# Graph-attention kernel: rework of the dense fallback tiles, early skip of gathers for flagged tiles, and more PSUM banks for the projection

A Trainium2 kernel in raw Bass, reviewed for correctness before it was run.

## The reference

~~~python
import numpy as np
import jax
import jax.numpy as jnp
def _softmax(x, axis=-1):
    return jax.nn.softmax(x, axis=axis)
def _gelu(x):
    return jax.nn.gelu(x, approximate=True)
def _silu(x):
    return jax.nn.silu(x)
def _sigmoid(x):
    return jax.nn.sigmoid(x)
def _layernorm(x, axis=-1, eps=1e-05):
    m = jnp.mean(x, axis=axis, keepdims=True)
    v = jnp.var(x, axis=axis, keepdims=True)
    return (x - m) / jnp.sqrt(v + eps)
def _scatter_add(tgt, idx, src, axis=0):
    return tgt.at[idx].add(src)
def _segment_sum(src, seg, n):
    return jax.ops.segment_sum(src, seg, n)
kernel_name = 'mk_adj_preln_d1_adj_r2_aa505f'
def setup_inputs(seed: int=0):
    np.random.seed(seed)
    _w = jnp.asarray
    def _rec_inputs():
        import jax
        import jax.numpy as jnp
        _gk = jax.random.key(seed)
        x = -0.000929 + 1 * jax.random.normal(jax.random.fold_in(_gk, 1), (8192, 128), jnp.float32)
        _w = (1.0 + jnp.arange(8192, dtype=jnp.float32)) ** (-0.5)
        _w = _w / _w.mean()
        _pij = jnp.clip(0.000488281 * _w[:, None] * _w[None, :], 0.0, 1.0)
        _a = jax.random.uniform(jax.random.fold_in(_gk, 2), (8192, 8192)) < _pij
        adj = _a.astype(jnp.int32)
        return (x, adj)
    x, adj = _rec_inputs()
    def _L0_gnn_setup():
        import jax, jax.numpy as jnp
        import numpy as np
        N = 4096
        IN = 128
        OUT = 128
        THR = 0.0001
        ALPHA = 0.2
        NEG = -1000000000.0
        key = jax.random.key(seed)
        k1, k2, k3, k4 = jax.random.split(key, 4)
        inp = jax.random.normal(k1, (N, IN), jnp.float32)
        W = jax.random.normal(k2, (IN, OUT), jnp.float32) * (1.414 * np.sqrt(2.0 / (IN + OUT)))
        a = jax.random.normal(k3, (2 * OUT, 1), jnp.float32) * (1.414 * np.sqrt(2.0 / (2 * OUT + 1)))
        adj = jax.random.randint(k4, (N, N), 0, 2, jnp.int32)
        return {'input': inp, 'W': W, 'a': a, 'adj': adj, 'M': N}
    _L0_gnn_all = _L0_gnn_setup()
    _L0_gnn_in = {k: v for k, v in _L0_gnn_all.items() if k in ('W', 'a')}
    del _L0_gnn_all
    return {'x': x, 'adj': adj, 'L0_gnn_W': _L0_gnn_in['W'], 'L0_gnn_a': _L0_gnn_in['a']}
def reference(x, adj, L0_gnn_W, L0_gnn_a):
    import jax
    import jax.numpy as jnp
    def _L0_gnn_ref(input, W, a, adj, M):
        import jax, jax.numpy as jnp
        import numpy as np
        N = 4096
        IN = 128
        OUT = 128
        THR = 0.0001
        ALPHA = 0.2
        NEG = -1000000000.0
        h = input @ W
        a_src = a[:OUT, 0]
        a_dst = a[OUT:, 0]
        e = jax.nn.leaky_relu((h[:M] @ a_src)[:, None] + (h @ a_dst)[None, :], negative_slope=ALPHA)
        valid = (adj[:M] > 0) & (h.sum(axis=1) != 0)[None, :]
        att = jax.nn.softmax(jnp.where(valid, e, NEG), axis=1)
        att = jnp.where(valid, att, 0.0)
        L = valid.sum(axis=1).astype(h.dtype)
        top = att.max(axis=1)
        attention = jnp.where(att >= THR, att, 0.0) * L[:, None]
        attention = jnp.where((top > THR)[:, None], attention, 0.0)
        h_prime = attention @ h
        return jax.nn.elu(h[:M] + h_prime)
    h = jnp.maximum(_layernorm(x, axis=-1), 0.0)
    x = x + _L0_gnn_ref(h, L0_gnn_W, L0_gnn_a, adj, 8192)
    return x
_drawn_inputs = setup_inputs
def setup_inputs(seed=0):
    import zlib
    import numpy as np
    out = dict(_drawn_inputs(seed))
    spreads = {}
    factors = {}
    for name, (base, spread) in spreads.items():
        noise = np.random.default_rng([zlib.crc32(name.encode()), seed]).standard_normal(out[name].shape)
        drawn = base * np.exp(spread * noise) if base else spread * noise
        out[name] = jnp.asarray(drawn.astype(out[name].dtype))
    for name, factor in factors.items():
        out[name] = (out[name] * factor).astype(out[name].dtype)
    return out
~~~

## The kernel before

This version passed the check below.

Parts that the change does not touch are left out, as marked.

~~~python
import concourse.bass as bass
from concourse import mybir
from contextlib import ExitStack
FP32 = mybir.dt.float32
BF16 = mybir.dt.bfloat16
I32 = mybir.dt.int32
ALU = mybir.AluOpType
ACT = mybir.ActivationFunctionType
AX = mybir.AxisListType.X
P = 128
LN_EPS = 1e-5
SLOPE = 0.2
THR = 1e-4
BIG = 1e30
F_BIG = 4e28
VALID_ABOVE = -1e28
def gat_kernel(nc, x, adj, w, a, out):
    N, D = x.shape
    NT = N // P
    HALF = N // 2
    GT = 2
    NG = NT // GT
    NB = NG // 2
    CELLS = 1024
    PACK = N // CELLS
    BANK = 512
    SPLIT = 256
    RUN = 16
    SEGS = 4
    KEYS = 2 * SEGS * 8
    SLOTS = 32
    ROW = D + 1
    QT = 4
    NQ = NT // QT
    PT = 2
    NX = 4
    XT = NT // NX
    WIDE = D + 3
    DIAG = 8
    EXP_OFF = (127 + 10) * CELLS
    PEN = 1 << 20
    EXP_MASK = 0x7F800000
    table = nc.dram_tensor("table", (N, ROW), FP32, kind="Internal").ap()
    d_line = nc.dram_tensor("d_line", (N // P, P), FP32, kind="Internal").ap()
# ... lines 45 to 50 left out
    with ctx:
        def sb(name, shape, dt):
            return ctx.enter_context(nc.sbuf_tensor(name, shape, dt))
        def pb(name, shape, dt=FP32):
            return ctx.enter_context(nc.psum_tensor(name, shape, dt))
        def sem(name):
            return ctx.enter_context(nc.semaphore(name))
# ... lines 58 to 61 left out
        G = gbuf[:, 0:2 * GT * SLOTS * ROW].rearrange("p (b i k r) -> p b i k r", b=2, i=GT, k=SLOTS)
# ... lines 63 to 68 left out
        V = sb("V", [P, GT, 2, KEYS], FP32)
# ... lines 70 to 73 left out
        cand = sb("cand", [P, GT, 2, KEYS], FP32)
        rest = sb("rest", [P, GT, KEYS], FP32)
        mx = sb("mx", [P, 4, GT], FP32)
        top = sb("top", [P, GT, SLOTS], FP32)
        pen = sb("pen", [P, 2, GT, SLOTS], FP32)
        idx = sb("idx", [P, 2, GT, SLOTS], I32)
        pens = sb("pens", [P, GT], FP32)
        need = sb("need", [GT, 2], I32)
        xm = sb("xm", [P, GT, SLOTS], FP32)
        e = sb("e", [P, GT, SLOTS], FP32)
        em = sb("em", [P, GT, SLOTS], FP32)
        q = sb("q", [P, GT, SLOTS], FP32)
        att = sb("att", [P, GT, SLOTS], FP32)
        keep = sb("keep", [P, GT, SLOTS], FP32)
# ... lines 88 to 117 left out
        hz = sb("hz", [P, NT], FP32)
        d_ok = sb("d_ok", [P, NT], FP32)
        dT = sb("dT", [NT, P], FP32)
        eps = sb("eps", [P, 1], FP32)
        relT = sb("relT", [P, 2, QT * P], FP32)
        xT_ps = [banks[4], banks[6]]
        h_ps = [banks[5], banks[7]]
        misc = banks[7]
        FQ = 4
        f_adj = adj_ring[:, 0:2, :].rearrange("p h c -> p (h c)").rearrange("p (q c) -> p q c", q=FQ)
        f_z = f_adj.bitcast(FP32)
        f_e = adj_ring[:, 2:4, :].rearrange("p h c -> p (h c)").bitcast(FP32).rearrange("p (q c) -> p q c", q=FQ)
        f_d = mask_ring[:, :, :].rearrange("p r c -> p (r c)").bitcast(FP32).rearrange("p (q c) -> p q c", q=FQ)
# ... lines 131 to 197 left out
        out_ready = sem("out_ready")
        out_stored = [sem(f"out_stored{u}") for u in range(2)]
        flagT_ready = sem("flagT_ready")
        flag_col_ready = sem("flag_col_ready")
        flag_row_ready = sem("flag_row_ready")
        flags_ready = sem("flags_ready")
        f_d_in = sem("f_d_in")
        f_h_in = sem("f_h_in")
        f_in = [sem(f"f_in{c}") for c in range(FQ)]
        f_x_in = sem("f_x_in")
        fchain = sem("fchain")
        f_pen_ready = sem("f_pen_ready")
        f_d_ready = sem("f_d_ready")
# ... lines 211 to 214 left out
        f_y_ready = sem("f_y_ready")
        f_least_ready = sem("f_least_ready")
        f_scale_ready = sem("f_scale_ready")
        f_q_ready = sem("f_q_ready")
        f_w_ready = sem("f_w_ready")
        f_T_ps_ready = sem("f_T_ps_ready")
        f_T_ready = sem("f_T_ready")
        f_T_used = sem("f_T_used")
        f_negy_ready = sem("f_negy_ready")
        f_expy_ready = sem("f_expy_ready")
        f_out_ready = sem("f_out_ready")
        f_stored = sem("f_stored")
        GATHER_STEPS = [(4, 6), (6, 7), (7, 8), (8, 9), (9, 10), (10, 12), (12, 16), (16, 24), (24, SLOTS)]
        DIAG_STEPS = [(DIAG, 12), (12, 16), (16, SLOTS)]
        F_CHUNKS = N // BANK
        F_CHAIN = 8
        F_BLOCK = 9
        assert (NT - 1) % F_BLOCK == 0
        def wait_mask(eng, g, r):
            if r == 0:
                eng.wait_ge(mask0_ready, g + 1)
            else:
                eng.wait_ge(mask_ready, 3 * g + r)
        class Order:
            def __init__(self, eng, s, base=0):
                self.eng, self.s, self.base, self.n = eng, s, base, 0
            def then(self, ins):
                ins.then_inc(self.s, 1)
                self.n += 1
            def settle(self, apart=False):
                self.eng.wait_ge(self.s, self.base + self.n)
                if apart:
                    stand_apart(self.eng)
        CONSTS = PACK + 8
        def stand_apart(eng):
            eng.sem_inc(wait_passed, 1)
        def for_other_flagged(eng, count, work):
            with eng.If(count > 1):
                with eng.Fori(0, (NT - 1) // F_BLOCK) as jb:
                    with eng.If(count > jb * F_BLOCK + 1):
                        with eng.Fori(0, F_BLOCK) as ji:
                            with eng.If(count > jb * F_BLOCK + ji + 1):
                                work(jb * F_BLOCK + ji + 1)
        block = ctx.enter_context(nc.Block())
        @block.sync
        def _(sp):
# ... lines 261 to 268 left out
            for r in range(4):
                sp.dma_start(adj_ring[:, r, :], adj_t[:, r // 2, r % 2, :]).then_inc(adj_in[r], 16)
            def adj_loads(g, last):
                if last:
                    return
                for r in range(4):
                    wait_mask(sp, g, r)
                    sp.dma_start(adj_ring[:, r, :], adj_t[:, GT * (g + 1) + r // 2, r % 2, :]).then_inc(adj_in[r], 16)
                    if isinstance(g, int) and g == 0:
                        sp.wait_ge(rows_ready, r + 1)
                        cs = slice(r * XT, (r + 1) * XT)
                        sp.dma_start(table_t[:, cs, :], ts[:, cs, 0:ROW]).then_inc(table_stored, 16)
            def body(b, ahead, behind, final):
                for u in range(2):
                    g = 2 * b + u
                    if ahead:
                        adj_loads(g, final and u == 1)
                    if isinstance(g, int) and g == 1:
                        sp.wait_ge(dT_ready, 1)
                        sp.dma_start(d_line, dT[:, :]).then_inc(d_stored, 16)
                        sp.wait_ge(table_stored, 16 * NX)
                    if behind:
                        sp.wait_ge(out_ready, g - 2 + 1)
                        sp.dma_start(out_t[:, bass.ds(GT * (g - 2), GT), :], out_sb[:, u, :, :]).then_inc(out_stored[u], 16)
                    own = [(g, u)] if ahead else []
                    if not behind:
                        own = [(0, 0), (1, 1)] if u else []
                    for gg, uu in own:
                        sp.dma_start(x_in[:, uu, :, :], x_t[:, bass.ds(GT * gg, GT), :]).then_inc(xh_in[uu], 16)
                        sp.dma_start(h_in[:, uu, :, :], table_t[:, bass.ds(GT * gg, GT), :]).then_inc(xh_in[uu], 16)
            def f_tile(j):
                t = sp.value_load(f_list[0:1, bass.ds(j, 1)], min_val=0, max_val=NT - 1)
# ... lines 301 to 305 left out
                sp.wait_ge(f_stored, 16 * (j + 1))
                stand_apart(sp)
            body(0, True, False, False)
            with sp.Fori(1, NB - 1) as b:
                body(b, True, True, False)
            body(NB - 1, True, True, True)
            sp.wait_ge(packed_ready, 4 * NG)
            sp.wait_ge(d_stored, 16)
            sp.dma_start(mask_ring[:, :, :].rearrange("p r c -> p (r c)").bitcast(FP32),
                         d_line.rearrange("(o t) p -> o (t p)", o=1).to_broadcast([P, N])).then_inc(f_d_in, 16)
            sp.wait_ge(flags_ready, 1)
            count = sp.value_load(f_count[0:1, 0:1], min_val=0, max_val=NT)
            def f_loads(j):
                t = sp.value_load(f_list[0:1, bass.ds(j, 1)], min_val=0, max_val=NT - 1)
                for c in range(FQ):
                    if not (isinstance(j, int) and j == 0):
                        sp.wait_ge(f_signs_ready, (j - 1) * FQ + c + 1)
                        sp.wait_ge(f_e_ready, (j - 1) * FQ + c + 1)
                    sp.dma_start(f_adj[:, c, :], adj_q[:, t, c, :]).then_inc(f_in[c], 16)
            with sp.If(count > 0):
                f_loads(0)
            sp.wait_ge(agg_ready, NG - 1)
            sp.dma_start(f_h, table_t).then_inc(f_h_in, 16)
            body(NB, False, True, False)
            for u in range(2):
                sp.wait_ge(out_stored[u], 16 * NB)
            with sp.If(count > 0):
                f_tile(0)
            for_other_flagged(sp, count, f_tile)
            sp.wait_ge(f_d_in, 16)
            sp.wait_ge(f_h_in, 16)
        @block.gpsimd
        def _(pool):
# ... lines 339 to 342 left out
            pool.iota(f_order[:, :], pattern=[[-1, NT]], base=NT, channel_multiplier=0,
                      allow_small_or_imprecise_dtypes=True).then_inc(consts, 1)
            pool.memset(f_far[:, :], -VALID_ABOVE).then_inc(consts, 1)
            pool.memset(f_big[:, :], F_BIG).then_inc(consts, 1)
            pool.wait_ge(ident0, 2)
            pool.affine_select(out=ident[:, :], in_=ident[:, :], compare_op=ALU.not_equal, fill=1.0, base=0,
# ... lines 349 to 353 left out
            pool.iota(cell_no[0:2, :].rearrange("p (a c) -> p a c", c=256), pattern=[[0, CELLS // 256], [1, 256]],
                      base=0, channel_multiplier=0, allow_small_or_imprecise_dtypes=True).then_inc(ident0, 1)
            pool.memset(cell_w[0:2, :], 1.0).then_inc(ident0, 1)
            pool.wait_ge(ident0, 4)
            pool.iota(cell_no[0:1, :].rearrange("p (a c) -> p a c", c=256), pattern=[[1, CELLS // 256], [0, 256]],
                      base=0, channel_multiplier=0, allow_small_or_imprecise_dtypes=True).then_inc(consts, 1)
            pool.memset(cell_w[0:1, :], 256.0).then_inc(consts, 1)
            for c in range(NX):
                cs = slice(c * XT, (c + 1) * XT)
                pool.wait_ge(mean_ready, c + 1)
                pool.tensor_tensor(xs[:, cs, :], xs[:, cs, :],
                                   neg_mean[:, cs].unsqueeze(2).to_broadcast([P, XT, D]), ALU.add).then_inc(xc_ready, 1)
            pool.wait_ge(table_stored, 16 * NX)
            def emit(b, ahead, behind):
# ... lines 368 to 395 left out
        def _(act):
# ... lines 397 to 419 left out
            def finish_group(b, g, u, first=False):
# ... lines 421 to 424 left out
                for i in range(GT):
                    left = act.value_load(need[i:i + 1, u:u + 1], min_val=0, max_val=SLOTS * PEN)
                    base = (GT * g + i) * SLOTS
                    def diagonals(k0, k1):
                        for k in range(k0, k1):
# ... lines 430 to 433 left out
                            nc.scalar.activation(diag[:, k % DIAG, :], ident[:, :], ACT.Copy,
                                                 scale=wts[:, i, k:k + 1]).then_inc(diag_ready, 1)
                    diagonals(0, DIAG)
                    for k0, k1 in DIAG_STEPS:
# ... lines 438 to 442 left out
                y = agg[u][:, 0:GT * D].rearrange("p (i d) -> p i d", i=GT)
                nc.scalar.activation(negy[:, :, :], y, ACT.Relu, scale=-1.0).then_inc(negy_ready, 1)
                act.wait_ge(negy_ready, g + 1)
                if not first or u:
                    act.wait_ge(out_ready, g)
                nc.scalar.activation(expy[:, :, :], negy[:, :, :], ACT.Exp, scale=-1.0).then_inc(expy_ready, 1)
            def emit(b, ahead, behind):
                for u in range(2):
# ... lines 451 to 455 left out
            PQ = NQ // NX
# ... lines 457 to 463 left out
            emit(0, True, False)
            emit(1, True, "first")
            with act.Fori(2, NB) as b:
                emit(b, True, True)
            def f_scores(j):
                t = act.value_load(f_list[0:1, bass.ds(j, 1)], min_val=0, max_val=NT - 1)
                for c in range(FQ):
                    act.wait_ge(f_in[c], 16 * (j + 1))
                    if c == 0 and not isinstance(j, int):
                        act.wait_ge(f_T_ps_ready, j * F_CHUNKS)
                    stand_apart(act)
                    nc.scalar.activation(f_e[:, c, :], f_adj[:, c, :], ACT.Relu, scale=-F_BIG,
                                         bias=f_big[:, 0:1]).then_inc(f_pen_ready, 1)
                for c in range(FQ):
                    act.wait_ge(f_d_ready, j * FQ + c + 1)
                    stand_apart(act)
                    nc.scalar.activation(f_z[:, c, :], f_e[:, c, :], ACT.Identity,
                                         bias=s_all[:, bass.ds(t, 1)]).then_inc(f_z_ready, 1)
                act.wait_ge(f_m_ready, j + 1)
                for c in range(FQ):
                    act.wait_ge(f_e_ready, j * FQ + c + 1)
                    nc.scalar.activation(f_e[:, c, :], f_e[:, c, :], ACT.Exp, bias=f_row[:, 0:1],
                                         accum_out=f_sum[:, c:c + 1]).then_inc(f_q_ready, 1)
            def f_sums(j):
                def signs(c):
                    act.wait_ge(f_z_ready, j * FQ + c + 1)
                    if c:
                        act.wait_ge(f_signs_ready, j * FQ + c)
                    nc.scalar.activation(f_sign, f_z[:, c, :], ACT.Sign, bias=f_far[:, 0:1],
                                         accum_out=f_signs[:, c:c + 1]).then_inc(f_signs_ready, 1)
                for c in range(FQ):
                    signs(c)
                for c in range(F_CHUNKS):
                    act.wait_ge(f_T_ps_ready, j * F_CHUNKS + c + 1)
                    if c >= 2:
                        act.wait_ge(f_T_used, j * F_CHUNKS + c - 1)
                    nc.scalar.activation(f_T[:, c % 2, :], banks[c % 2][:, :], ACT.Copy).then_inc(f_T_ready, 1)
                act.wait_ge(f_y_ready, j + 1)
                nc.scalar.activation(negy[:, 0, :], f_y[:, :], ACT.Relu, scale=-1.0).then_inc(f_negy_ready, 1)
                act.wait_ge(f_negy_ready, j + 1)
                nc.scalar.activation(expy[:, 0, :], negy[:, 0, :], ACT.Exp, scale=-1.0).then_inc(f_expy_ready, 1)
            def f_tile(j):
                f_scores(j)
                f_sums(j)
            finish_group(NB, NG - 2, 0)
            act.wait_ge(flags_ready, 1)
            count = act.value_load(f_count[0:1, 0:1], min_val=0, max_val=NT)
            with act.If(count > 0):
                f_scores(0)
            finish_group(NB, NG - 1, 1)
            with act.If(count > 0):
                f_sums(0)
            for_other_flagged(act, count, f_tile)
        @block.vector
        def _(dve):
            v = Order(dve, vchain)
            def means(c):
# ... lines 521 to 523 left out
                v.settle()
                nc.vector.tensor_scalar(neg_mean[:, cs], sums[:, cs], -1.0 / D, None, ALU.mult).then_inc(mean_ready, 1)
            def variances(c):
                dve.wait_ge(sq_ready, c + 1)
                nc.vector.tensor_reduce(sq_sums[:, c * XT:(c + 1) * XT], sq[:, :, :], AX, ALU.add).then_inc(var_ready, 1)
            def rows(c):
                cs = slice(c * XT, (c + 1) * XT)
                dve.wait_ge(std_ready, c + 1)
                nc.vector.reciprocal(rstd[:, cs], std[:, cs]).then_inc(rstd_ready, 1)
                dve.wait_ge(rstd_ready, c + 1)
                for m in range(c * XT // PT, (c + 1) * XT // PT):
                    tiles = slice(m * PT, (m + 1) * PT)
                    dve.wait_ge(h_ps_ready, m + 1)
                    nc.vector.tensor_tensor(ts[:, tiles, :], h_ps[m % 2][:, 0:PT * WIDE].rearrange("p (t r) -> p t r", r=WIDE),
                                            rstd[:, tiles].unsqueeze(2).to_broadcast([P, PT, WIDE]),
                                            ALU.mult).then_inc(h_ready, 1)
                dve.wait_ge(h_ready, (c + 1) * XT // PT)
                v.then(nc.vector.tensor_scalar(hz[:, cs], ts[:, cs, D + 2], 0.0, -BIG, ALU.is_equal, ALU.mult))
                v.then(nc.vector.tensor_copy(s_all[:, cs], ts[:, cs, D + 1]))
                v.settle()
                nc.vector.tensor_tensor(d_ok[:, cs], ts[:, cs, D], hz[:, cs], ALU.add).then_inc(d_ok_ready, 1)
                dve.wait_ge(d_ok_ready, c + 1)
                nc.vector.tensor_copy(ts[:, cs, D], d_ok[:, cs]).then_inc(rows_ready, 1)
            def make_mask(g, r):
                dve.wait_ge(adj_in[r], 16 * (g + 1))
                if not (isinstance(g, int) and g == 0):
                    dve.wait_ge(packed_ready, 4 * (g - 1) + r + 1)
                nc.vector.tensor_scalar(mask_ring[:, r, :], adj_ring[:, r, :], 0, None,
                                        ALU.is_gt).then_inc(mask_ready if r else mask0_ready, 1)
            def take_keys(g, i):
                dve.wait_ge(packed_ready, 4 * g + 2 * i + 2)
                stand_apart(dve)
                for bk in range(2):
                    segs = packed[2 * i + bk][:, :].rearrange("p (a s r) -> p s a r", s=SEGS, r=RUN)
                    for n in range(SEGS):
                        k0 = (bk * SEGS + n) * 8
                        last = nc.vector.max(V[:, i, 0, k0:k0 + 8], segs[:, n, :, :])
                last.then_inc(keys_taken, 1)
            def decode(g, u, o):
                o.settle()
# ... lines 564 to 594 left out
                            o.then(nc.vector.tensor_scalar(mx[:, 3, :], mx[:, 2, :], float(CELLS), None, ALU.is_ge))
                        o.settle(apart=True)
                o.then(nc.vector.tensor_scalar(pen[:, u, :, :], top[:, :, :], float(EXP_OFF), float(PEN), ALU.is_lt, ALU.mult))
                o.then(nc.vector.scalar_tensor_tensor(flag_all[:, bass.ds(GT * g, GT)], top[:, :, SLOTS - 1], float(EXP_OFF),
                                                      mx[:, 3, :], ALU.is_ge, ALU.max))
                o.settle()
                nc.vector.tensor_reduce(pens[:, :], pen[:, u, :, :], AX, ALU.add).then_inc(pens_ready, 1)
                nc.vector.scalar_tensor_tensor(idx[:, u, :, :], top[:, :, :], float(-EXP_OFF), pen[:, u, :, :],
                                               ALU.add, ALU.add).then_inc(idx_ready, 1)
            def scores(b, g, u, o):
                dve.wait_ge(gathered[u], 16 * GT * SLOTS * b)
                o.then(nc.vector.scalar_tensor_tensor(xm[:, :, :], pen[:, u, :, :], -BIG / PEN, G[:, u, :, :, D],
                                                      ALU.mult, ALU.add))
                o.settle()
                o.then(nc.vector.tensor_tensor(att[:, :, :], xm[:, :, :],
                                               s_all[:, bass.ds(GT * g, GT)].unsqueeze(2).to_broadcast([P, GT, SLOTS]),
# ... lines 611 to 620 left out
            def weights(g, u, o):
# ... lines 622 to 632 left out
                nc.vector.tensor_tensor(wts[:, :, :], keep[:, :, :],
                                        r_gain[:, :].unsqueeze(2).to_broadcast([P, GT, SLOTS]), ALU.mult).then_inc(wts_ready, 1)
            def finish(b, g, u, o):
                dve.wait_ge(expy_ready, g + 1)
                dve.wait_ge(xh_in[u], 32 * b)
# ... lines 638 to 642 left out
                nc.vector.scalar_tensor_tensor(out_sb[:, u, :, :], elu1[:, :, :], -1.0, x_in[:, u, :, :],
                                               ALU.add, ALU.add).then_inc(out_ready, 1)
            def emit(b, ahead, behind, o):
                for u in range(2):
# ... lines 647 to 660 left out
                        take_keys(g, 1)
                        decode(g, u, o)
                    if behind:
                        finish(b, g - 2, u, o)
                    if ahead:
                        dve.wait_ge(pensT_ready, g + 1)
                        nc.vector.tensor_reduce(need[:, u:u + 1], pensT, AX, ALU.min).then_inc(need_ready, 1)
                    if not behind and u:
                        dve.wait_ge(dT_ps_ready, 1)
                        nc.vector.tensor_copy(dT[:, :], misc[0:NT, 0:P]).then_inc(dT_ready, 1)
            means(0)
            dve.wait_ge(wT_ps_ready, 1)
            nc.vector.tensor_copy(wT[:, :], misc[:, 0:P]).then_inc(wT_ready, 1)
            means(1)
            dve.wait_ge(wa_ps_ready, 1)
            nc.vector.tensor_copy(w_ext[:, D:WIDE], misc[:, P:P + 3]).then_inc(wa_ready, 1)
            means(2)
            variances(0)
# ... lines 679 to 693 left out
            dve.wait_ge(flagT_ready, 1)
            nc.vector.tensor_reduce(f_flag_c[:, :], small[0:NT, 384:384 + P], AX, ALU.max).then_inc(flag_col_ready, 1)
            dve.wait_ge(flag_row_ready, 1)
            flag_row = small[0:1, 0:NT]
            v.then(nc.vector.tensor_tensor(f_keys[:, :], flag_row, f_order[:, :], ALU.mult))
            v.then(nc.vector.tensor_reduce(f_counted[:, :], flag_row, AX, ALU.add))
            v.settle()
            for k in range(0, NT, 8):
                v.then(nc.vector.max(f_sorted[:, k:k + 8], f_keys[:, :]))
                v.settle()
                if k + 8 < NT:
                    v.then(nc.vector.match_replace(out=f_keys[:, :], in_to_replace=f_sorted[:, k:k + 8],
                                                   in_values=f_keys[:, :], imm_value=0.0))
                    v.settle()
            v.then(nc.vector.tensor_scalar(f_list[:, 0:NT], f_sorted[:, :], -1.0, float(NT), ALU.mult, ALU.add))
            v.settle()
            nc.vector.tensor_copy(f_count[:, :], f_counted[:, :]).then_inc(flags_ready, 1)
            o = Order(dve, vloop, peeled + (NB - 2) * per_body)
            neg_m, z_max, m_slope, m_one, signs, deg, z_sum, inv, gain, least, scale = (
                f_row[:, c:c + 1] for c in range(11))
            def f_scores(j):
                t = dve.value_load(f_list[0:1, bass.ds(j, 1)], min_val=0, max_val=NT - 1)
                o = Order(dve, fchain, j * F_CHAIN)
                for c in range(FQ):
                    dve.wait_ge(f_pen_ready, j * FQ + c + 1)
                    stand_apart(dve)
                    nc.vector.tensor_tensor_reduce(out=f_e[:, c, :], in0=f_d[:, c, :], in1=f_e[:, c, :], scale=1.0,
                                                   scalar=-3e38, op0=ALU.subtract, op1=ALU.max,
                                                   accum_out=f_max[:, c:c + 1]).then_inc(f_d_ready, 1)
                dve.wait_ge(f_d_ready, (j + 1) * FQ)
                o.then(nc.vector.tensor_reduce(z_max, f_max[:, :], AX, ALU.max))
                o.settle()
                o.then(nc.vector.tensor_scalar(m_slope, z_max, s_all[:, bass.ds(t, 1)], -SLOPE, ALU.add, ALU.mult))
                o.then(nc.vector.tensor_scalar(m_one, z_max, s_all[:, bass.ds(t, 1)], -1.0, ALU.add, ALU.mult))
                o.settle()
                nc.vector.tensor_tensor(neg_m, m_slope, m_one, ALU.min).then_inc(f_m_ready, 1)
                for c in range(FQ):
                    dve.wait_ge(f_z_ready, j * FQ + c + 1)
                    nc.vector.scalar_tensor_tensor(f_e[:, c, :], f_z[:, c, :], SLOPE, f_z[:, c, :],
                                                   ALU.mult, ALU.max).then_inc(f_e_ready, 1)
                return o
            def f_weights(j, o):
                dve.wait_ge(f_q_ready, (j + 1) * FQ)
                o.then(nc.vector.tensor_reduce(z_sum, f_sum[:, :], AX, ALU.add))
                o.settle()
                nc.vector.tensor_scalar(least, z_sum, THR, None, ALU.mult).then_inc(f_least_ready, 1)
                dve.wait_ge(f_least_ready, j + 1)
                for c in range(FQ):
                    nc.vector.scalar_tensor_tensor(f_e[:, c, :], f_e[:, c, :], least, f_e[:, c, :],
                                                   ALU.is_ge, ALU.mult).then_inc(f_w_ready, 1)
            def f_finish(j, o):
                t = dve.value_load(f_list[0:1, bass.ds(j, 1)], min_val=0, max_val=NT - 1)
                dve.wait_ge(f_signs_ready, (j + 1) * FQ)
                o.then(nc.vector.tensor_reduce(signs, f_signs[:, :], AX, ALU.add))
                o.then(nc.vector.reciprocal(inv, z_sum))
                o.settle()
                o.then(nc.vector.tensor_scalar(deg, signs, float(N), 0.5, ALU.add, ALU.mult))
                o.settle()
                o.then(nc.vector.scalar_tensor_tensor(gain, inv, THR, deg, ALU.is_gt, ALU.mult))
                o.settle()
                nc.vector.tensor_tensor(scale, gain, inv, ALU.mult).then_inc(f_scale_ready, 1)
                assert o.n == F_CHAIN, o.n
                dve.wait_ge(f_scale_ready, j + 1)
                dve.wait_ge(f_T_used, (j + 1) * F_CHUNKS)
                nc.vector.scalar_tensor_tensor(f_y[:, :], agg[0][:, 0:D], scale,
                                               f_h[:, bass.ds(t, 1), 0:D].rearrange("p t d -> p (t d)"),
                                               ALU.mult, ALU.add).then_inc(f_y_ready, 1)
                dve.wait_ge(f_expy_ready, j + 1)
                dve.wait_ge(f_x_in, 16 * (j + 1))
                nc.vector.scalar_tensor_tensor(elu1[:, 0, :], f_y[:, :], 0.0, expy[:, 0, :],
                                               ALU.max, ALU.add).then_inc(f_out_ready, 1)
                dve.wait_ge(f_out_ready, 2 * j + 1)
                nc.vector.scalar_tensor_tensor(f_out[:, :], elu1[:, 0, :], -1.0, f_x[:, :],
                                               ALU.add, ALU.add).then_inc(f_out_ready, 1)
                dve.wait_ge(f_stored, 16 * (j + 1))
                stand_apart(dve)
            def f_tile(j):
                o = f_scores(j)
                f_weights(j, o)
                f_finish(j, o)
            scores(NB, NG - 2, 0, o)
            weights(NG - 2, 0, o)
            finish(NB, NG - 2, 0, o)
            dve.wait_ge(flags_ready, 1)
            count = dve.value_load(f_count[0:1, 0:1], min_val=0, max_val=NT)
            with dve.If(count > 0):
                dve.wait_ge(f_d_in, 16)
                fo = f_scores(0)
            scores(NB, NG - 1, 1, o)
            weights(NG - 1, 1, o)
            with dve.If(count > 0):
                f_weights(0, fo)
            finish(NB, NG - 1, 1, o)
            with dve.If(count > 0):
                dve.wait_ge(f_h_in, 16)
                f_finish(0, fo)
            for_other_flagged(dve, count, f_tile)
        @block.tensor
        def _(pe):
            pe.wait_ge(consts, CONSTS)
            pe.wait_ge(w_in, 48)
            nc.tensor.transpose(misc[:, 0:P], w_ext[:, 0:D], ident[:, :]).then_inc(wT_ps_ready, 1)
            pe.wait_ge(wT_ready, 1)
            nc.tensor.matmul(misc[:, P:P + 3], wT[:, :], a_sb[:, :], start=True, stop=True).then_inc(wa_ps_ready, 1)
            pe.wait_ge(wa_ready, 1)
            def transposes(n):
# ... lines 800 to 802 left out
                for i in range(QT):
                    last = nc.tensor.transpose(xT_ps[n % 2][:, i * P:(i + 1) * P], xs[:, QT * n + i, :], ident[:, :])
                last.then_inc(xT_ps_ready, 1)
            transposes(0)
            for n in range(NQ):
                if n + 1 < NQ:
                    transposes(n + 1)
                pe.wait_ge(relT_ready, n + 1)
                for m in range(n * QT // PT, (n + 1) * QT // PT):
                    if m >= 2:
                        pe.wait_ge(h_ready, m - 1)
                    for k in range(PT):
                        i = (m * PT + k) % QT
                        last = nc.tensor.matmul(h_ps[m % 2][:, k * WIDE:(k + 1) * WIDE],
                                                relT[:, n % 2, i * P:(i + 1) * P], w_ext[:, :], start=True, stop=True)
                    last.then_inc(h_ps_ready, 1)
            pe.wait_ge(h_ready, NT // PT)
            def pack(g, r, more):
                i, half = divmod(r, 2)
                wait_mask(pe, g, r)
                if half == 0 and more:
                    pe.wait_ge(keys_taken, GT * (g - 1) + i + 1)
                for bk in range(2):
# ... lines 826 to 830 left out
                    for k in range(PACK // 2):
                        last = nc.tensor.matmul(bank, pack_w[:, half * (PACK // 2) + k, :],
                                                of_bank(mask_ring[:, r, k * CELLS:(k + 1) * CELLS]), start=False,
                                                stop=(half == 1 and k == PACK // 2 - 1))
                last.then_inc(packed_ready, 1)
            def weigh(b, g, u, first):
                for i in range(GT):
# ... lines 838 to 856 left out
                    last = nc.tensor.matmul(acc, ident[:, :], h_in[:, u, i, 0:D], start=False, stop=True)
                last.then_inc(agg_ready, 1)
            def emit(b, ahead, behind, first=False):
                for u in range(2):
# ... lines 861 to 866 left out
                    if ahead:
                        pe.wait_ge(pens_ready, g + 1)
                        if behind or u:
                            pe.wait_ge(need_ready, g)
                        nc.tensor.transpose(pensT, pens[:, :], ident[:, :]).then_inc(pensT_ready, 1)
                    if not behind and u:
                        pe.wait_ge(d_ok_ready, NX)
                        nc.tensor.transpose(misc[0:NT, 0:P], d_ok[:, :], ident[:, :]).then_inc(dT_ps_ready, 1)
            emit(0, True, False)
            emit(1, True, True, True)
            with pe.Fori(2, NB) as b:
                emit(b, True, True)
            pe.wait_ge(need_ready, NG)
            nc.tensor.transpose(small[0:NT, 384:384 + P], flag_all[:, :], ident[:, :]).then_inc(flagT_ready, 1)
            pe.wait_ge(flag_col_ready, 1)
            nc.tensor.transpose(small[0:1, 0:NT], f_flag_c[:, :], ident[0:NT, 0:NT]).then_inc(flag_row_ready, 1)
            emit(NB, False, True)
            pe.wait_ge(flags_ready, 1)
            pe.wait_ge(f_h_in, 16)
            pe.wait_ge(out_ready, NG - 1)
            def f_tile(j):
                def f_transposes(c):
                    if c >= 2:
                        pe.wait_ge(f_T_ready, j * F_CHUNKS + c - 1)
                    pe.wait_ge(f_w_ready, j * FQ + c // 4 + 1)
                    for i in range(QT):
                        c0 = (c % 4 * QT + i) * P
                        last = nc.tensor.transpose(banks[c % 2][:, i * P:(i + 1) * P],
                                                   f_e[:, c // 4, c0:c0 + P], ident[:, :])
                    last.then_inc(f_T_ps_ready, 1)
                f_transposes(0)
                for c in range(F_CHUNKS):
                    if c + 1 < F_CHUNKS:
                        f_transposes(c + 1)
                    pe.wait_ge(f_T_ready, j * F_CHUNKS + c + 1)
                    for i in range(QT):
                        last = nc.tensor.matmul(agg[0][:, 0:D], f_T[:, c % 2, i * P:(i + 1) * P],
                                                f_h[:, QT * c + i, 0:D], start=(c == 0 and i == 0),
                                                stop=(c == F_CHUNKS - 1 and i == QT - 1))
                    last.then_inc(f_T_used, 1)
                pe.wait_ge(f_y_ready, j + 1)
                stand_apart(pe)
# ... lines 909 to 912 left out
_INS = ["x", "adj", "L0_gnn_W", "L0_gnn_a"]
_OUTS = [((8192, 128), "float32")]
def kernel(**inputs):
# ... lines 916 to 921 left out
    for name in _INS:
        a = _np.ascontiguousarray(inputs[name])
        arrays[f"in_{name}_dram"] = a
        args.append(nc.dram_tensor(f"in_{name}_dram", a.shape, _mybir.dt.from_np(a.dtype), kind="ExternalInput").ap())
    for i, (shape, dtype) in enumerate(_OUTS):
        dt = _mybir.dt.from_np(_np.dtype(dtype))
        args.append(nc.dram_tensor(f"out_{i}_dram", shape, dt, kind="ExternalOutput").ap())
# ... lines 929 to 932 left out
~~~

## The change

The change shortens the tail of the kernel and the work spent on tiles that the dense fallback recomputes anyway. A tile with a flagged row now reports `need = SLOTS * PEN`, so its optional gathers and diagonals are skipped. In the fallback, VectorE builds three of four penalty chunks and copies every odd transposed chunk out of PSUM, while ScalarE keeps the rest. The `f_d` load, the count and the first eight list entries come earlier, the rest of the list is built later, and the projection rotates over the `packed` banks as well.

~~~diff
--- before.py
+++ after.py
@@ -76,9 +76,11 @@
         mx = sb("mx", [P, 4, GT], FP32)
         top = sb("top", [P, GT, SLOTS], FP32)
         pen = sb("pen", [P, 2, GT, SLOTS], FP32)
         idx = sb("idx", [P, 2, GT, SLOTS], I32)
+        pen_sum = sb("pen_sum", [P, GT], FP32)
         pens = sb("pens", [P, GT], FP32)
+        least = sb("least", [GT, 2], FP32)
         need = sb("need", [GT, 2], I32)
         xm = sb("xm", [P, GT, SLOTS], FP32)
         e = sb("e", [P, GT, SLOTS], FP32)
         em = sb("em", [P, GT, SLOTS], FP32)
@@ -120,9 +122,10 @@
         dT = sb("dT", [NT, P], FP32)
         eps = sb("eps", [P, 1], FP32)
         relT = sb("relT", [P, 2, QT * P], FP32)
         xT_ps = [banks[4], banks[6]]
-        h_ps = [banks[5], banks[7]]
+        h_ps = [banks[5], banks[7], *packed]
+        HB = len(h_ps)
         misc = banks[7]
         FQ = 4
         f_adj = adj_ring[:, 0:2, :].rearrange("p h c -> p (h c)").rearrange("p (q c) -> p q c", q=FQ)
         f_z = f_adj.bitcast(FP32)
@@ -200,8 +203,9 @@
         flagT_ready = sem("flagT_ready")
         flag_col_ready = sem("flag_col_ready")
         flag_row_ready = sem("flag_row_ready")
         flags_ready = sem("flags_ready")
+        list_ready = sem("list_ready")
         f_d_in = sem("f_d_in")
         f_h_in = sem("f_h_in")
         f_in = [sem(f"f_in{c}") for c in range(FQ)]
         f_x_in = sem("f_x_in")
@@ -217,18 +221,19 @@
         f_scale_ready = sem("f_scale_ready")
         f_q_ready = sem("f_q_ready")
         f_w_ready = sem("f_w_ready")
         f_T_ps_ready = sem("f_T_ps_ready")
-        f_T_ready = sem("f_T_ready")
+        f_T_ready = [sem(f"f_T_ready{c}") for c in range(2)]
         f_T_used = sem("f_T_used")
         f_negy_ready = sem("f_negy_ready")
         f_expy_ready = sem("f_expy_ready")
         f_out_ready = sem("f_out_ready")
         f_stored = sem("f_stored")
         GATHER_STEPS = [(4, 6), (6, 7), (7, 8), (8, 9), (9, 10), (10, 12), (12, 16), (16, 24), (24, SLOTS)]
         DIAG_STEPS = [(DIAG, 12), (12, 16), (16, SLOTS)]
         F_CHUNKS = N // BANK
-        F_CHAIN = 8
+        FV = 3
+        F_CHAIN = FV + 8
         F_BLOCK = 9
         assert (NT - 1) % F_BLOCK == 0
         def wait_mask(eng, g, r):
             if r == 0:
@@ -249,8 +254,9 @@
         def stand_apart(eng):
             eng.sem_inc(wait_passed, 1)
         def for_other_flagged(eng, count, work):
             with eng.If(count > 1):
+                eng.wait_ge(list_ready, NT // 8)
                 with eng.Fori(0, (NT - 1) // F_BLOCK) as jb:
                     with eng.If(count > jb * F_BLOCK + 1):
                         with eng.Fori(0, F_BLOCK) as ji:
                             with eng.If(count > jb * F_BLOCK + ji + 1):
@@ -286,8 +292,13 @@
                     if isinstance(g, int) and g == 1:
                         sp.wait_ge(dT_ready, 1)
                         sp.dma_start(d_line, dT[:, :]).then_inc(d_stored, 16)
                         sp.wait_ge(table_stored, 16 * NX)
+                    if final and u == 1:
+                        sp.wait_ge(packed_ready, 4 * NG)
+                        sp.wait_ge(d_stored, 16)
+                        sp.dma_start(mask_ring[:, :, :].rearrange("p r c -> p (r c)").bitcast(FP32),
+                                     d_line.rearrange("(o t) p -> o (t p)", o=1).to_broadcast([P, N])).then_inc(f_d_in, 16)
                     if behind:
                         sp.wait_ge(out_ready, g - 2 + 1)
                         sp.dma_start(out_t[:, bass.ds(GT * (g - 2), GT), :], out_sb[:, u, :, :]).then_inc(out_stored[u], 16)
                     own = [(g, u)] if ahead else []
@@ -308,13 +319,10 @@
             body(0, True, False, False)
             with sp.Fori(1, NB - 1) as b:
                 body(b, True, True, False)
             body(NB - 1, True, True, True)
-            sp.wait_ge(packed_ready, 4 * NG)
-            sp.wait_ge(d_stored, 16)
-            sp.dma_start(mask_ring[:, :, :].rearrange("p r c -> p (r c)").bitcast(FP32),
-                         d_line.rearrange("(o t) p -> o (t p)", o=1).to_broadcast([P, N])).then_inc(f_d_in, 16)
             sp.wait_ge(flags_ready, 1)
+            sp.wait_ge(list_ready, 1)
             count = sp.value_load(f_count[0:1, 0:1], min_val=0, max_val=NT)
             def f_loads(j):
                 t = sp.value_load(f_list[0:1, bass.ds(j, 1)], min_val=0, max_val=NT - 1)
                 for c in range(FQ):
@@ -466,11 +474,11 @@
             with act.Fori(2, NB) as b:
                 emit(b, True, True)
             def f_scores(j):
                 t = act.value_load(f_list[0:1, bass.ds(j, 1)], min_val=0, max_val=NT - 1)
-                for c in range(FQ):
+                for c in range(FV, FQ):
                     act.wait_ge(f_in[c], 16 * (j + 1))
-                    if c == 0 and not isinstance(j, int):
+                    if c == FV and not isinstance(j, int):
                         act.wait_ge(f_T_ps_ready, j * F_CHUNKS)
                     stand_apart(act)
                     nc.scalar.activation(f_e[:, c, :], f_adj[:, c, :], ACT.Relu, scale=-F_BIG,
                                          bias=f_big[:, 0:1]).then_inc(f_pen_ready, 1)
@@ -490,15 +498,15 @@
                     if c:
                         act.wait_ge(f_signs_ready, j * FQ + c)
                     nc.scalar.activation(f_sign, f_z[:, c, :], ACT.Sign, bias=f_far[:, 0:1],
                                          accum_out=f_signs[:, c:c + 1]).then_inc(f_signs_ready, 1)
-                for c in range(FQ):
-                    signs(c)
-                for c in range(F_CHUNKS):
+                for c in range(0, F_CHUNKS, 2):
                     act.wait_ge(f_T_ps_ready, j * F_CHUNKS + c + 1)
-                    if c >= 2:
+                    if c:
                         act.wait_ge(f_T_used, j * F_CHUNKS + c - 1)
-                    nc.scalar.activation(f_T[:, c % 2, :], banks[c % 2][:, :], ACT.Copy).then_inc(f_T_ready, 1)
+                    nc.scalar.activation(f_T[:, 0, :], banks[0][:, :], ACT.Copy).then_inc(f_T_ready[0], 1)
+                    if c // 2 < FQ:
+                        signs(c // 2)
                 act.wait_ge(f_y_ready, j + 1)
                 nc.scalar.activation(negy[:, 0, :], f_y[:, :], ACT.Relu, scale=-1.0).then_inc(f_negy_ready, 1)
                 act.wait_ge(f_negy_ready, j + 1)
                 nc.scalar.activation(expy[:, 0, :], negy[:, 0, :], ACT.Exp, scale=-1.0).then_inc(f_expy_ready, 1)
@@ -506,8 +514,9 @@
                 f_scores(j)
                 f_sums(j)
             finish_group(NB, NG - 2, 0)
             act.wait_ge(flags_ready, 1)
+            act.wait_ge(list_ready, 1)
             count = act.value_load(f_count[0:1, 0:1], min_val=0, max_val=NT)
             with act.If(count > 0):
                 f_scores(0)
             finish_group(NB, NG - 1, 1)
@@ -533,9 +542,9 @@
                 dve.wait_ge(rstd_ready, c + 1)
                 for m in range(c * XT // PT, (c + 1) * XT // PT):
                     tiles = slice(m * PT, (m + 1) * PT)
                     dve.wait_ge(h_ps_ready, m + 1)
-                    nc.vector.tensor_tensor(ts[:, tiles, :], h_ps[m % 2][:, 0:PT * WIDE].rearrange("p (t r) -> p t r", r=WIDE),
+                    nc.vector.tensor_tensor(ts[:, tiles, :], h_ps[m % HB][:, 0:PT * WIDE].rearrange("p (t r) -> p t r", r=WIDE),
                                             rstd[:, tiles].unsqueeze(2).to_broadcast([P, PT, WIDE]),
                                             ALU.mult).then_inc(h_ready, 1)
                 dve.wait_ge(h_ready, (c + 1) * XT // PT)
                 v.then(nc.vector.tensor_scalar(hz[:, cs], ts[:, cs, D + 2], 0.0, -BIG, ALU.is_equal, ALU.mult))
@@ -597,11 +606,14 @@
                 o.then(nc.vector.tensor_scalar(pen[:, u, :, :], top[:, :, :], float(EXP_OFF), float(PEN), ALU.is_lt, ALU.mult))
                 o.then(nc.vector.scalar_tensor_tensor(flag_all[:, bass.ds(GT * g, GT)], top[:, :, SLOTS - 1], float(EXP_OFF),
                                                       mx[:, 3, :], ALU.is_ge, ALU.max))
                 o.settle()
-                nc.vector.tensor_reduce(pens[:, :], pen[:, u, :, :], AX, ALU.add).then_inc(pens_ready, 1)
+                o.then(nc.vector.tensor_reduce(pen_sum[:, :], pen[:, u, :, :], AX, ALU.add))
                 nc.vector.scalar_tensor_tensor(idx[:, u, :, :], top[:, :, :], float(-EXP_OFF), pen[:, u, :, :],
                                                ALU.add, ALU.add).then_inc(idx_ready, 1)
+                o.settle()
+                nc.vector.scalar_tensor_tensor(pens[:, :], flag_all[:, bass.ds(GT * g, GT)], -2.0 * SLOTS * PEN,
+                                               pen_sum[:, :], ALU.mult, ALU.add).then_inc(pens_ready, 1)
             def scores(b, g, u, o):
                 dve.wait_ge(gathered[u], 16 * GT * SLOTS * b)
                 o.then(nc.vector.scalar_tensor_tensor(xm[:, :, :], pen[:, u, :, :], -BIG / PEN, G[:, u, :, :, D],
                                                       ALU.mult, ALU.add))
@@ -663,9 +675,15 @@
                     if behind:
                         finish(b, g - 2, u, o)
                     if ahead:
                         dve.wait_ge(pensT_ready, g + 1)
-                        nc.vector.tensor_reduce(need[:, u:u + 1], pensT, AX, ALU.min).then_inc(need_ready, 1)
+                        o.then(nc.vector.tensor_reduce(least[:, 0:1], pensT, AX, ALU.min))
+                        o.settle()
+                        o.then(nc.vector.tensor_scalar(least[:, 1:2], least[:, 0:1], 0.0, float(SLOTS * PEN),
+                                                       ALU.is_lt, ALU.mult))
+                        o.settle()
+                        nc.vector.tensor_tensor(need[:, u:u + 1], least[:, 0:1], least[:, 1:2],
+                                                ALU.max).then_inc(need_ready, 1)
                     if not behind and u:
                         dve.wait_ge(dT_ps_ready, 1)
                         nc.vector.tensor_copy(dT[:, :], misc[0:NT, 0:P]).then_inc(dT_ready, 1)
             means(0)
@@ -697,27 +715,34 @@
             flag_row = small[0:1, 0:NT]
             v.then(nc.vector.tensor_tensor(f_keys[:, :], flag_row, f_order[:, :], ALU.mult))
             v.then(nc.vector.tensor_reduce(f_counted[:, :], flag_row, AX, ALU.add))
             v.settle()
-            for k in range(0, NT, 8):
-                v.then(nc.vector.max(f_sorted[:, k:k + 8], f_keys[:, :]))
+            def list_tiles(k):
+                ks = slice(k, k + 8)
+                v.then(nc.vector.max(f_sorted[:, ks], f_keys[:, :]))
                 v.settle()
-                if k + 8 < NT:
-                    v.then(nc.vector.match_replace(out=f_keys[:, :], in_to_replace=f_sorted[:, k:k + 8],
-                                                   in_values=f_keys[:, :], imm_value=0.0))
-                    v.settle()
-            v.then(nc.vector.tensor_scalar(f_list[:, 0:NT], f_sorted[:, :], -1.0, float(NT), ALU.mult, ALU.add))
-            v.settle()
+                v.then(nc.vector.match_replace(out=f_keys[:, :], in_to_replace=f_sorted[:, ks],
+                                               in_values=f_keys[:, :], imm_value=0.0))
+                nc.vector.tensor_scalar(f_list[:, ks], f_sorted[:, ks], -1.0, float(NT), ALU.mult,
+                                               ALU.add).then_inc(list_ready, 1)
+                v.settle()
+            list_tiles(0)
             nc.vector.tensor_copy(f_count[:, :], f_counted[:, :]).then_inc(flags_ready, 1)
-            o = Order(dve, vloop, peeled + (NB - 2) * per_body)
-            neg_m, z_max, m_slope, m_one, signs, deg, z_sum, inv, gain, least, scale = (
+            neg_m, z_max, m_slope, m_one, signs, deg, z_sum, inv, gain, bar, scale = (
                 f_row[:, c:c + 1] for c in range(11))
             def f_scores(j):
                 t = dve.value_load(f_list[0:1, bass.ds(j, 1)], min_val=0, max_val=NT - 1)
                 o = Order(dve, fchain, j * F_CHAIN)
                 for c in range(FQ):
-                    dve.wait_ge(f_pen_ready, j * FQ + c + 1)
-                    stand_apart(dve)
+                    if c < FV:
+                        dve.wait_ge(f_in[c], 16 * (j + 1))
+                        if c == 0 and not isinstance(j, int):
+                            dve.wait_ge(f_T_ps_ready, j * F_CHUNKS)
+                        o.then(nc.vector.tensor_scalar(f_e[:, c, :], f_adj[:, c, :], 0, F_BIG, ALU.is_le, ALU.mult))
+                        o.settle(apart=True)
+                    else:
+                        dve.wait_ge(f_pen_ready, j * (FQ - FV) + c - FV + 1)
+                        stand_apart(dve)
                     nc.vector.tensor_tensor_reduce(out=f_e[:, c, :], in0=f_d[:, c, :], in1=f_e[:, c, :], scale=1.0,
                                                    scalar=-3e38, op0=ALU.subtract, op1=ALU.max,
                                                    accum_out=f_max[:, c:c + 1]).then_inc(f_d_ready, 1)
                 dve.wait_ge(f_d_ready, (j + 1) * FQ)
@@ -735,15 +760,20 @@
             def f_weights(j, o):
                 dve.wait_ge(f_q_ready, (j + 1) * FQ)
                 o.then(nc.vector.tensor_reduce(z_sum, f_sum[:, :], AX, ALU.add))
                 o.settle()
-                nc.vector.tensor_scalar(least, z_sum, THR, None, ALU.mult).then_inc(f_least_ready, 1)
+                nc.vector.tensor_scalar(bar, z_sum, THR, None, ALU.mult).then_inc(f_least_ready, 1)
                 dve.wait_ge(f_least_ready, j + 1)
                 for c in range(FQ):
-                    nc.vector.scalar_tensor_tensor(f_e[:, c, :], f_e[:, c, :], least, f_e[:, c, :],
+                    nc.vector.scalar_tensor_tensor(f_e[:, c, :], f_e[:, c, :], bar, f_e[:, c, :],
                                                    ALU.is_ge, ALU.mult).then_inc(f_w_ready, 1)
             def f_finish(j, o):
                 t = dve.value_load(f_list[0:1, bass.ds(j, 1)], min_val=0, max_val=NT - 1)
+                for c in range(1, F_CHUNKS, 2):
+                    dve.wait_ge(f_T_ps_ready, j * F_CHUNKS + c + 1)
+                    if c >= 2:
+                        dve.wait_ge(f_T_used, j * F_CHUNKS + c - 1)
+                    nc.vector.tensor_copy(f_T[:, 1, :], banks[1][:, :]).then_inc(f_T_ready[1], 1)
                 dve.wait_ge(f_signs_ready, (j + 1) * FQ)
                 o.then(nc.vector.tensor_reduce(signs, f_signs[:, :], AX, ALU.add))
                 o.then(nc.vector.reciprocal(inv, z_sum))
                 o.settle()
@@ -770,20 +800,24 @@
             def f_tile(j):
                 o = f_scores(j)
                 f_weights(j, o)
                 f_finish(j, o)
+            o = Order(dve, vloop, peeled + (NB - 2) * per_body)
+            dve.wait_ge(flags_ready, 1)
+            dve.wait_ge(list_ready, 1)
+            count = dve.value_load(f_count[0:1, 0:1], min_val=0, max_val=NT)
             scores(NB, NG - 2, 0, o)
             weights(NG - 2, 0, o)
-            finish(NB, NG - 2, 0, o)
-            dve.wait_ge(flags_ready, 1)
-            count = dve.value_load(f_count[0:1, 0:1], min_val=0, max_val=NT)
             with dve.If(count > 0):
                 dve.wait_ge(f_d_in, 16)
                 fo = f_scores(0)
+            finish(NB, NG - 2, 0, o)
             scores(NB, NG - 1, 1, o)
             weights(NG - 1, 1, o)
             with dve.If(count > 0):
                 f_weights(0, fo)
+            for k in range(8, NT, 8):
+                list_tiles(k)
             finish(NB, NG - 1, 1, o)
             with dve.If(count > 0):
                 dve.wait_ge(f_h_in, 16)
                 f_finish(0, fo)
@@ -808,13 +842,13 @@
                 if n + 1 < NQ:
                     transposes(n + 1)
                 pe.wait_ge(relT_ready, n + 1)
                 for m in range(n * QT // PT, (n + 1) * QT // PT):
-                    if m >= 2:
-                        pe.wait_ge(h_ready, m - 1)
+                    if m >= HB:
+                        pe.wait_ge(h_ready, m - HB + 1)
                     for k in range(PT):
                         i = (m * PT + k) % QT
-                        last = nc.tensor.matmul(h_ps[m % 2][:, k * WIDE:(k + 1) * WIDE],
+                        last = nc.tensor.matmul(h_ps[m % HB][:, k * WIDE:(k + 1) * WIDE],
                                                 relT[:, n % 2, i * P:(i + 1) * P], w_ext[:, :], start=True, stop=True)
                     last.then_inc(h_ps_ready, 1)
             pe.wait_ge(h_ready, NT // PT)
             def pack(g, r, more):
@@ -886,9 +920,9 @@
             pe.wait_ge(out_ready, NG - 1)
             def f_tile(j):
                 def f_transposes(c):
                     if c >= 2:
-                        pe.wait_ge(f_T_ready, j * F_CHUNKS + c - 1)
+                        pe.wait_ge(f_T_ready[c % 2], j * (F_CHUNKS // 2) + c // 2)
                     pe.wait_ge(f_w_ready, j * FQ + c // 4 + 1)
                     for i in range(QT):
                         c0 = (c % 4 * QT + i) * P
                         last = nc.tensor.transpose(banks[c % 2][:, i * P:(i + 1) * P],
@@ -897,9 +931,9 @@
                 f_transposes(0)
                 for c in range(F_CHUNKS):
                     if c + 1 < F_CHUNKS:
                         f_transposes(c + 1)
-                    pe.wait_ge(f_T_ready, j * F_CHUNKS + c + 1)
+                    pe.wait_ge(f_T_ready[c % 2], j * (F_CHUNKS // 2) + c // 2 + 1)
                     for i in range(QT):
                         last = nc.tensor.matmul(agg[0][:, 0:D], f_T[:, c % 2, i * P:(i + 1) * P],
                                                 f_h[:, QT * c + i, 0:D], start=(c == 0 and i == 0),
                                                 stop=(c == F_CHUNKS - 1 and i == QT - 1))
~~~

## The check

The check is the build for the chip, then a run in the instruction-level simulator with its race detector on. The run must end, and the outputs must be finite and agree with the reference within bounds. The ways it can end:

A. it passes
B. a data race: two accesses to the same memory (SBUF, PSUM or DRAM) that nothing orders, a PSUM bank conflict among them
C. a semaphore race: a wait that different increments can meet, or an increment or clear that is not ordered with a wait and can change what the wait sees
D. deadlock or hang: instructions wait on each other for ever, whether the build finds the cycle, the simulator stops, or the run times out
E. NaN or inf turns up in an output or on the way
F. wrong values: finite, but they differ from the reference by more than the check allows
G. a read of memory that was never written or still holds another tile's data, or an access out of bounds
H. the build refuses the kernel: no space, an operand or instruction that the hardware rules do not allow, or a check of the builder such as low-precision accumulation
I. the chip stops the program with an error

## The review, before the run

**Projection banks.**
- `HB` is 6 if `packed` has four banks, as `packed[2 * i + bk]` implies.
- Trip m reuses the bank of m-6, and `pe.wait_ge(h_ready, m - HB + 1)` is exactly that bank's evacuation.
- `pack` starts only after `pe.wait_ge(h_ready, NT // PT)`, so no `packed` bank is written while VectorE reads it.

**`need` path.**
- `pen_sum` is chained and settled before `pens` reads it. `flag_all` was settled earlier.
- A flagged row gives at most -2^26 + 2^25, which is negative. `least[:, 1:2]` then becomes 2^25, exact in fp32 and equal to `max_val`. An unflagged tile keeps its old minimum.
- `least` and `pens` are rewritten one group later, after `pensT_ready`. PE raises that only past `need_ready, g`, so the older reads are over.
- The fallback scalar is renamed `bar`, so `least` in `emit` is the SBUF tensor.
- Three more chained ops per group go on `vloop`. `per_body` is in left-out lines and must be derived from `o.n`.

**Stale `G`.**
- Tile 0 is surely flagged (row 0 expects about 180 neighbours), so its slots 4 to 31 are now read ungathered at g = 0.
- `G` takes 16512 floats of `gbuf`; `xs` plus `ts` take 16576. That size and `pool.wait_ge(table_stored, ...)` suggest the slots hold old finite rows.
- Other tiles already read ungathered slots. The wrong output is stored first, then replaced: SP waits `out_stored[u], 16 * NB` before `f_tile(0)`.

**Early `f_d` load.**
- SP waits `packed_ready, 4 * NG` in the last trip before storing group 29 and loading group 31.
- Packing group 31 needs only adjacency loads issued at g = 30. `weigh(29)` and `finish(29)` need loads and stores issued at g = 29. There is no cycle.
- `mask_ring` has no later reader as a mask.

**List.**
- `list_ready` is 1 after `list_tiles(0)` and 8 at the end, equal to `NT // 8`.
- SP, ScalarE and VectorE wait for 1 before index 0. `for_other_flagged` waits for 8. Only VectorE increments it.
- `f_keys` is settled around each `max` and `match_replace`.

**Penalties.**
- `is_le` then `mult` gives the same 0 or `F_BIG` as the Relu for 0/1 adjacency.
- `f_pen_ready` rises once per tile, and the wait value is j + 1.
- Chain count: 3 + 1 + 2 + 1 + 2 + 1 + 1 = 11 = `F_CHAIN`.
- ScalarE overwrites `f_adj` through `f_z` only after `f_d_ready`, which follows the settled read.
- For later tiles both writers of `f_e` wait `f_T_ps_ready, j * F_CHUNKS`.

**Split copies.**
- There is one semaphore per engine, eight increments each per tile.
- Chunk 2 waits `f_T_ready[0]` >= 8j + 1 and chunk 3 waits `f_T_ready[1]` >= 8j + 1; the matmul of chunk c waits for one more than c // 2.
- Overwriting `f_T` waits for `f_T_used` of chunk c-2. Across tiles, VectorE's wait for all 16 and `f_y_ready` cover it.
- ScalarE reads bank 0 and VectorE bank 1, each after PE's increment.

**Reordered tail.**
- VectorE runs `f_scores(0)` before `finish(30)`. ScalarE's half comes after `finish_group(30)`, which needs nothing from VectorE later than `weights(30)` and `out_ready` 30.
- `finish_group(31)` waits for `finish(30)`, which follows `f_scores(0)` on VectorE. No loop closes.
- `finish(30)` still precedes `weights(31)`, so `wts` is free.
- PE starts the fallback after `out_ready, NG - 1`, so `agg[0]` is read out first.

**Least trust.** The left-out allocations deserve the least trust: the initial contents of `gbuf`, and whether `f_sign` shares bytes with `f_T` now that signs and copies interleave. After that comes how `per_body` is computed.

A 0.77, B 0.07, C 0.01, D 0.04, E 0.02, F 0.03, G 0.03, H 0.02, I 0.01

Forecast: A

## The result

The version passed the check.

## Why

The pass agrees with the review's trace. No earlier try or ablation is shown, so what follows rests on the printed lines and this one run.

**Projection over six banks.** `packed[2 * i + bk]` uses four banks, so `HB` is 6. Trip m reuses the bank of trip m-6, and `pe.wait_ge(h_ready, m - HB + 1)` counts that evacuation. A wait for one fewer would let PE overwrite a bank VectorE still reads. Leaving `m % 2` on VectorE alone would read other banks than PE wrote.

**The name `least`.** `emit` closes over the SBUF tensor `least` of the outer function. VectorE's function formerly assigned a local `least` from `f_row`, and the change renames it `bar`. With the old name kept, the first call of `emit` would meet an unassigned local and the build would stop in Python.

**`need`.** A flagged row adds -2^26 to at most 2^25, so the minimum is negative and becomes 2^25. That is exact in fp32 and equals `SLOTS * PEN`, the limit of ScalarE's `value_load`. Without the second step a negative value would reach that load.

**Reuse of the small tensors.** `pens` and `pen_sum` are rewritten in the next group's `decode`, after VectorE has waited `pensT_ready, g + 1` for this group. `least` is rewritten after the next group's `pensT_ready`, which PE gives only past the wait on `need_ready`.

**Penalty counts.** ScalarE now makes one penalty chunk per tile, and VectorE waits `j * (FQ - FV) + c - FV + 1`, that is j + 1. The old `j * FQ + c + 1` would ask for 4 at j = 0 after one increment and hang. The chain of 11 is closed by `assert o.n == F_CHAIN, o.n`, which stops the build on a miscount.

**Two copying engines.** ScalarE raises `f_T_ready[0]` and VectorE `f_T_ready[1]`. For chunk 2, PE waits for 8j + 1 on the first. With one shared semaphore, an increment from either engine could meet a wait meant for the other.

**The list.** `flags_ready` does not cover the `tensor_scalar` of the later `list_tiles` calls, which come after it and are counted by `list_ready`. The added waits for 1, and for `NT // 8` before other tiles, order the reads of `f_list`.

**Reordered tail.** VectorE runs `f_scores(0)` before `finish(NB, NG - 2, 0, o)`. ScalarE runs its own `f_scores(0)` before `finish_group(NB, NG - 1, 1)`, which waits for that `finish` through `out_ready`. Swapping ScalarE's two steps would close a cycle: ScalarE would wait for `out_ready` 31, while VectorE would wait earlier in its code for ScalarE's `f_z_ready`.

**Early `f_d` load.** `packed_ready, 4 * NG` is the last of 128 pack increments, so nothing reads `mask_ring` as a mask afterwards.

**Not settled.** The expected degrees make only tile 0 sure to be flagged: row 0 expects about 180 neighbours, while a row of tile 1 expects about 16 or fewer. What the `mx` test flags is left out. Whether the fallback ran for j >= 1 is therefore not shown, nor are its counts at those j. The contents of ungathered `G` slots and the calculation of `per_body` are also left out; the pass agrees with both on this input.

## On a chip

A simulator pass leaves the chip's timing and any speed gain open; not run. ScalarE and VectorE can now read banks 0 and 1 at the same time: the Trainium skill's PSUM page measures different banks as clean and one bank × quadrant as an error, and the code keeps each engine on its own bank behind PE's increments. Nothing shown says how closely the simulator models such collisions.

## The review in hindsight

The forecast was right. The deciding steps were the counts worked out with numbers: 11 for the chain, j + 1 for `f_pen_ready`, and 8j + 1 for both copy semaphores. With them went the placing of both `f_scores(0)` halves in each engine's code order, which ruled out a cycle in the tail. It also saw that the rename to `bar` keeps `least` free.

Two weaknesses are real but small. "`least` and `pens` are rewritten one group later, after `pensT_ready`" merges two chains: `pens` is guarded by the wait for its own group, `least` by the next group's wait together with PE's wait on `need_ready`. Both hold. The review also checked the formulas for later tiles without noting that the input makes only tile 0 sure to be flagged, so a run may not exercise them.

Its least-trusted places, the `gbuf` contents, the `f_sign` and `f_T` allocations and `per_body`, are in lines left out above, and the caution was fair.

## What to carry to other kernels

When work is divided between two engines, recount every wait on the semaphore of the engine that lost work, and give each producer its own semaphore where different increments could meet a consumer's wait. When steps in a tail are reordered, write each engine's sequence down and follow every wait to an increment that stands before any wait back. When a buffer rotation grows, change the index on both sides and the reuse distance in the wait together. Ask as well whether the test input reaches the later trips of a data-dependent loop, since a pass is silent about those it does not run.
